# A change to a kernel

A Trainium2 kernel in raw Bass. Each change is traced through the code before it is run; then its result is given, and at the end why.

## The inputs

From the reference program:

~~~python
kernel_name = 'mk_decoder_postln_d2_seqx_r8_7ba2c5'
~~~

The reference program's inputs, by name, type and shape:

~~~text
x: float32 [4, 256, 128]
ctx_512: float32 [4, 1601, 64]
L0_attn_Wq: float32 [128, 128]
L0_attn_bq: float32 [128]
L0_attn_Wk: float32 [128, 128]
L0_attn_bk: float32 [128]
L0_attn_Wv: float32 [128, 128]
L0_attn_bv: float32 [128]
L0_attn_Wo: float32 [128, 128]
L0_attn_bo: float32 [128]
L0_xattn_Wk: float32 [128, 128]
L0_xattn_bk: float32 [128]
L0_xattn_Wq: float32 [128, 128]
L0_xattn_bq: float32 [128]
L0_xattn_Wv: float32 [128, 128]
L0_xattn_bv: float32 [128]
L0_xattn_Wck: float32 [64, 128]
L0_xattn_bck: float32 [128]
L0_xattn_Wcq: float32 [128, 128]
L0_xattn_bcq: float32 [128]
L0_xattn_Wcv: float32 [64, 128]
L0_xattn_bcv: float32 [128]
L0_xattn_Wp: float32 [128, 128]
L0_xattn_bp: float32 [128]
L0_ffn_Wg: float32 [8, 128]
L0_ffn_W1: float32 [8, 256, 128]
L0_ffn_b1: float32 [8, 256]
L0_ffn_W2: float32 [8, 256, 128]
L0_ffn_b2: float32 [8, 256]
L0_ffn_W3: float32 [8, 128, 256]
L0_ffn_b3: float32 [8, 128]
L1_attn_w_in: float32 [128, 256]
L1_attn_b_in: float32 [256]
L1_attn_w_gx: float32 [8, 32, 16]
L1_attn_b_gx: float32 [128]
L1_attn_w_ga: float32 [8, 32, 16]
L1_attn_b_ga: float32 [128]
L1_attn_a_real_param: float32 [128]
L1_attn_a_imag_param: float32 [128]
L1_attn_w_out: float32 [256, 128]
L1_attn_b_out: float32 [128]
L1_xattn_Wq: float32 [128, 128]
L1_xattn_bq: float32 [128]
L1_xattn_Wk: float32 [64, 128]
L1_xattn_bk: float32 [128]
L1_xattn_Wv: float32 [64, 128]
L1_xattn_bv: float32 [128]
L1_ffn_w1_w: float32 [512, 128]
L1_ffn_w1_s: float32 [512]
L1_ffn_w2_w: float32 [512, 128]
L1_ffn_w2_s: float32 [512]
L1_ffn_h1_w: float32 [512, 512]
L1_ffn_h1_s: float32 [512]
L1_ffn_h2_w: float32 [512, 512]
L1_ffn_h2_s: float32 [512]
L1_ffn_w3_w: float32 [128, 512]
L1_ffn_w3_s: float32 [128]
~~~

## The kernel

This version passes the check below. Parts that the changes do not touch are left out, as marked.

~~~python
from contextlib import ExitStack
import numpy as np
import concourse.bass as bass
from concourse import mybir
ALU = mybir.AluOpType
ACT = mybir.ActivationFunctionType
AX = mybir.AxisListType
F32 = mybir.dt.float32
BF16 = mybir.dt.bfloat16
F32R = mybir.dt.float32r
U32 = mybir.dt.uint32
NB, TQ, C = 4, 256, 128
T = NB * TQ
H, HD = 16, 8
TK, CC = 1601, 64
NKT = (TK + 127) // 128
KLAST = TK - 128 * (NKT - 1)
NG = H // 4
NU = NB * NG
NST = NKT + 2
ROWS = 6 * HD
PROWS = 2 * ROWS
KROWS = PROWS + 4
VW = HD + 1
E, DFF = 8, 256
HID = 512
CH = 512
# ... lines 28 to 32 left out
SLOTS = 3
# ... lines 34 to 36 left out
ROUND12 = 3072.0
PI = float(np.pi)
def columns_of(tensor, widths):
    at, views = 0, []
    for w in widths:
        views.append(tensor[:, at:at + w])
        at += w
    return views
def reciprocals(dve, den, part, done):
    dve.reciprocal(den[:, 1, :], den[:, 0, :]).then_inc(done, 1)
    dve.wait_ge(done, 1)
    dve.tensor_copy(part[:, 0, :], den[:, 1, :]).then_inc(done, 1)
    dve.wait_ge(done, 2)
    dve.tensor_tensor(den[:, 2, :], den[:, 1, :], part[:, 0, :], ALU.subtract).then_inc(done, 1)
    dve.wait_ge(done, 3)
    dve.tensor_copy(part[:, 1, :], den[:, 2, :]).then_inc(done, 1)
    dve.wait_ge(done, 4)
    dve.tensor_tensor(part[:, 2, :], den[:, 2, :], part[:, 1, :], ALU.subtract).then_inc(done, 1)
def decoder_program(nc, a, out):
    persistent = ExitStack()
    with persistent:
        def keep(name, shape, dt=F32):
            return persistent.enter_context(nc.sbuf_tensor(name, shape, dt))
        first_sems = ExitStack()
        sem_owner = [first_sems]
        first_named = []
        def sems(stack, *names):
            made = [sem_owner[0].enter_context(nc.semaphore(n)) for n in names]
            if sem_owner[0] is first_sems:
                first_named.extend(made)
            return made
        X = keep("X", [C, T])
        R = keep("R", [C, T])
        base = keep("base", [128, a["base"].shape[1]])
        mean_out, averager, ident, biases = columns_of(base, [C, C, 128, len(BIAS_COLUMNS)])
        ctx_t = keep("ctx_t", [128, NB, TK])
        col = {n: biases[:, i:i + 1] for i, n in enumerate(BIAS_COLUMNS)}
        kc_scr = nc.dram_tensor("kc_scr", [3, NB, 128, TK], BF16).ap()
        xs_scr = {n: nc.dram_tensor(f"{n}_scr", [6, NB, 128, TQ], BF16).ap() for n in ("ks", "qs", "qc")}
        vc_scr = nc.dram_tensor("vc_scr", [NB, NG, 128, NKT * 4 * VW], F32).ap()
        vs_scr = nc.dram_tensor("vs_scr", [NB, NG, 128, 2 * 4 * VW], F32).ap()
        exp_scr = nc.dram_tensor("exp_scr", [E, 2, 128, 3 * DFF], F32).ap()
        comb_scr = nc.dram_tensor("comb_scr", [E, T], F32).ap()
        def ln_parts(stack, tag, psum_c, psum_v, r_ready, apart=False):
            sq = stack.enter_context(nc.sbuf_tensor(f"{tag}_sq", [C, T], F32))
            lnv = stack.enter_context(nc.sbuf_tensor(f"{tag}_ln", [C, T], F32))
            rstd = stack.enter_context(nc.sbuf_tensor(f"{tag}_rstd", [C, T], F32))
            centred, squared, var_ready, lnv_ready, rstd_ready, x_ready = sems(
                stack, *[f"{tag}_{n}" for n in ("centred", "squared", "var", "lnv", "rstd", "x")])
            def pe(c):
                nc.tensor.wait_ge(r_ready, c + 1)
                nc.tensor.matmul(psum_c[:, c, :], mean_out, R[:, c * CH:(c + 1) * CH],
                                 start=True, stop=True).then_inc(centred, 1)
            def pe2(c):
                nc.tensor.wait_ge(squared, c + 1)
                nc.tensor.matmul(psum_v[:, c, :], averager, sq[:, c * CH:(c + 1) * CH],
                                 start=True, stop=True).then_inc(var_ready, 1)
            def act(c):
                nc.scalar.wait_ge(centred, c + 1)
                nc.scalar.activation(sq[:, c * CH:(c + 1) * CH], psum_c[:, c, :], ACT.Square).then_inc(squared, 1)
            def act_log(c):
                s = slice(c * CH, (c + 1) * CH)
                nc.scalar.wait_ge(var_ready, c + 1)
                nc.scalar.activation(lnv[:, s], psum_v[:, c, :], ACT.Ln, bias=col["eps"]).then_inc(lnv_ready, 1)
            def act_exp(c):
                s = slice(c * CH, (c + 1) * CH)
                nc.scalar.wait_ge(lnv_ready, c + 1)
                nc.scalar.activation(rstd[:, s], lnv[:, s], ACT.Exp, scale=-0.5).then_inc(rstd_ready, 1)
            def dve(c):
                s = slice(c * CH, (c + 1) * CH)
                nc.vector.wait_ge(rstd_ready, c + 1)
                nc.vector.tensor_tensor(X[:, s], psum_c[:, c, :], rstd[:, s], ALU.mult).then_inc(x_ready, 1)
            def act2(c):
                act_log(c)
                act_exp(c)
            parts = pe, pe2, act, act2, dve, x_ready
            return (*parts, act_log, act_exp) if apart else parts
        up_w = [[keep(f"up_{part}{s}", [128, 2 * DFF], F32R) for part in ("high", "low")] for s in range(2)]
        down_w = [[keep(f"down_{part}{s}", [128, DFF], F32R) for part in ("high", "low")] for s in range(2)]
        exp_bias = [keep(f"exp_bias{s}", [128, 2 * (DFF // 128)]) for s in range(2)]
# ... lines 117 to 135 stand in the diff
        persistent.enter_context(slots_scope)
        def slot(name, shape, dt):
            return slots_scope.enter_context(nc.sbuf_tensor(name, shape, dt))
        kc = [slot(f"kc{s}", [128, 2, TK], BF16) for s in range(SLOTS)]
        ks = [slot(f"ks{s}", [128, 2, TQ], BF16) for s in range(SLOTS)]
        qq = [slot(f"qq{s}", [128, 2, 2, 2, TQ], BF16) for s in range(SLOTS)]
        vv = [slot(f"vv{s}", [128, NST, 4 * VW], F32) for s in range(SLOTS)]
        ident_b = slot("ident_b", [128, 128], BF16)
        mask_kq = slot("mask_kq", [128, 128], BF16)
        mask_qk = slot("mask_qk", [128, 128], BF16)
        slot_in = [persistent.enter_context(nc.semaphore(f"slot_in{s}")) for s in range(SLOTS)]
        filled = persistent.enter_context(nc.semaphore("filled"))
        ld_masks, v_out, w_out = (persistent.enter_context(nc.semaphore(n)) for n in ("ld_masks", "v_out", "w_out"))
        j_out = [persistent.enter_context(nc.semaphore(f"j_out{n}")) for n in ("0", "1", "_x")]
        with ExitStack() as st:
            def sb(name, shape, dt=F32):
                return st.enter_context(nc.sbuf_tensor(name, shape, dt))
            att_w = sb("att_w", [128, a["att_w"].shape[1]])
            wq0, wk0, wv0, wo0, bv0, half_neg, neg_col = columns_of(att_w, [C] * 6 + [1])
            proj_w = sb("proj_w", [128, a["proj_w"].shape[1]])
            wck, wx_ks, wx_qs, wx_qc, wcv, wv_x, bv_x = columns_of(proj_w, [C] * 4 + [H * VW] * 3)
            masks_f = sb("masks_f", [128, 2, 128])
            qt = sb("qt", [C, T])
            kt = sb("kt", [C, T])
            qsq = sb("qsq", [C, T])
            ksq = sb("ksq", [C, T])
            ksum = sb("ksum", [128, 8])
            v0 = sb("v0", [128, 8, C + 1])
            e1 = sb("e1", [128, 2, 2 * TQ])
            p0 = sb("p0", [128, NB, 2 * TQ])
            rden = sb("rden", [128, 8])
            o_tok = qt[:].rearrange("p (t n) -> p t n", t=8)
            o_chan = kt
            hi = sb("hi", [C, 2, TK], BF16)
            mid = sb("mid", [C, 2, TK], BF16)
            low = sb("low", [C, 2, TK], BF16)
            x_parts = [sb(f"x_{n}", [C, 3, T], BF16) for n in ("hi", "mid", "low")]
            rem = sb("rem", [C, 2, 512])
            vst = sb("vst", [128, 2, NG, NKT, 4 * VW])
            vss = sb("vss", [128, NB, NG, 2, 4 * VW])
            ps = st.enter_context(nc.psum_tensor("ps1", [128, 8, 512], F32))
            (ld_att, ld_base, ld_proj, ld_x, cleared, ones_set, masks_b) = sems(
                st, "ld_att", "ld_base", "ld_proj", "ld_x", "cleared", "ones_set", "masks_b")
            ld_ctx = sems(st, *[f"ld_ctx{b}" for b in range(NB)])
            (g_qk, g_qk_sb, g_sq, g_ksum, g_ksum_sb, g_v, g_v_sb, g_s, g_e1, g_p, g_o, g_rden, g_otok, g_t, g_ochan,
             g_wo, g_r) = sems(st, *[f"g_{n}" for n in (
                 "qk", "qk_sb", "sq", "ksum", "ksum_sb", "v", "v_sb", "s", "e1", "p", "o", "rden", "otok", "t", "ochan",
                 "wo", "r")])
            (j_ps, j_hi, j_rem, j_mid, c_low, x_low, v_ps, v_sb) = sems(
                st, "j_ps", "j_hi", "j_rem", "j_mid", "c_low", "x_low", "v_ps", "v_sb")
            groups = [("kc", 0), ("kc", 1), ("ks", "bks"), ("qs", "bqs"), ("qc", "bqc"), ("kc", 2), ("kc", 3)]
            wx = {"ks": wx_ks, "qs": wx_qs, "qc": wx_qc}
            pieces = []
            for gi, (kind, _) in enumerate(groups):
                width = TK if kind == "kc" else T
                pieces += [(gi, c0, min(512, width - c0)) for c0 in range(0, width, 512)]
            last_piece = [max(j for j, p in enumerate(pieces) if p[0] == gi) for gi in range(len(groups))]
            is_ctx = [groups[p[0]][0] == "kc" for p in pieces]
            def parts_of(j):
                gi, c0, w = pieces[j]
                if is_ctx[j]:
                    return [buf[:, groups[gi][1] % 2, c0:c0 + w] for buf in (hi, mid, low)]
                return [buf[:, gi - 2, c0:c0 + w] for buf in x_parts]
            def wait_parts_left(engine, j):
                if is_ctx[j] and groups[pieces[j][0]][1] >= 2:
                    engine.wait_ge(j_out[groups[pieces[j][0]][1] % 2], 16 * 3)
            def lows(j):
                return (c_low if is_ctx[j] else x_low), sum(is_ctx[i] == is_ctx[j] for i in range(j + 1))
            ctx_values = {b: [(b, t0, min(3, NKT - t0)) for t0 in range(0, NKT, 3)] for b in range(NB)}
            values_order = [*ctx_values[0], *ctx_values[1], *[("x", b) for b in range(NB)], *ctx_values[2], *ctx_values[3]]
            def values_done(b):
                return 1 + max(n for n, v in enumerate(values_order) if v[0] == b)
            X_VALUES = 1 + max(n for n, v in enumerate(values_order) if v[0] == "x")
            by_chunk = ps[:, 4:8, :].rearrange("p (c k) n -> p c k n", k=2)
            pe_ln, pe_ln2, act_ln, act_ln2, dve_ln, x_ready = ln_parts(st, "ln1", by_chunk[:, :, 0], by_chunk[:, :, 1], g_r)
            with nc.Block() as block:
                def parts_out(sp, gi):
                    kind, j = groups[gi][0], last_piece[gi]
                    sp.wait_ge(j_hi, j + 1)
                    sp.wait_ge(j_mid, j + 1)
                    sp.wait_ge(*lows(j))
                    if kind == "kc":
                        b = groups[gi][1]
                        for part, src in enumerate((hi, mid, low)):
                            sp.dma_start(kc_scr[part, b], src[:, b % 2, :]).then_inc(j_out[b % 2], 16)
                    else:
                        for r in range(6):
                            src = x_parts[(KPART if kind == "ks" else QPART)[r]]
                            sp.dma_start(xs_scr[kind][r].rearrange("b p t -> p b t"),
                                         src[:, gi - 2, :].rearrange("p (b t) -> p b t", b=NB)).then_inc(j_out[2], 16)
                @block.sync
                def _(sp):
# ... lines 228 to 234 stand in the diff
                    sp.wait_ge(w_out, 16)
# ... lines 236 to 242 stand in the diff
                    pool.memset(vst[:, :, :, NKT - 1, :], 0.0).then_inc(cleared, 1)
                    pool.wait_ge(cleared, 1)
                    for s in range(SLOTS):
                        pool.memset(qq[s][:], 0.0).then_inc(filled, 1)
                        pool.wait_ge(filled, 3 * s + 1)
                        pool.memset(kc[s][PROWS:128], 1.0).then_inc(filled, 1)
                        pool.wait_ge(filled, 3 * s + 2)
                        pool.memset(ks[s][PROWS:128], 1.0).then_inc(filled, 1)
                        pool.wait_ge(filled, 3 * s + 3)
                        if s == 0:
                            pool.wait_ge(ld_base, 16)
                            pool.wait_ge(ld_masks, 16)
                            for i, (dst, src) in enumerate(((ident_b, ident), (mask_kq, masks_f[:, 0, :]),
                                                            (mask_qk, masks_f[:, 1, :]))):
                                pool.tensor_copy(dst[:], src).then_inc(masks_b, 1)
                                pool.wait_ge(masks_b, i + 1)
                    def low_part(j):
                        wait_parts_left(pool, j)
                        pool.wait_ge(j_mid, j + 1)
                        pool.tensor_tensor(parts_of(j)[2], rem[:, j % 2, 0:pieces[j][2]], parts_of(j)[1],
                                           ALU.subtract).then_inc(c_low, 1)
                    def values_out(b):
                        pool.wait_ge(v_sb, values_done(b))
                        pool.dma_start(vc_scr[b].rearrange("g p n -> p g n"),
                                       vst[:, b % 2].rearrange("p g t n -> p g (t n)")).then_inc(v_out, 16)
                    for gi, (kind, b) in enumerate(groups):
                        if kind == "kc":
                            for j in range(last_piece[gi] - 3, last_piece[gi] + 1):
                                low_part(j)
                            values_out(b)
                        elif kind == "ks":
                            pool.wait_ge(v_sb, X_VALUES)
                            pool.dma_start(vs_scr.rearrange("b g p n -> p (b g) n"),
                                           vss[:].rearrange("p b g t n -> p (b g) (t n)")).then_inc(w_out, 16)
                    pool.wait_ge(v_out, 16 * NB)
                @block.tensor
                def _(pe):
                    def keys(j):
                        gi, c0, w = pieces[j]
                        kind, b = groups[gi]
                        if j >= 2:
                            pe.wait_ge(j_rem, j - 1)
                        if kind == "kc":
                            pe.wait_ge(ld_ctx[b], 16)
                            pe.matmul(ps[:, j % 2, 0:w], wck, ctx_t[:, b, c0:c0 + w], start=True, stop=True).then_inc(j_ps, 1)
                        else:
                            pe.wait_ge(x_ready, c0 // CH + 1)
                            pe.matmul(ps[:, j % 2, 0:w], wx[kind], X[:, c0:c0 + w], start=True, stop=True).then_inc(j_ps, 1)
                    def values(n):
                        if n >= 2:
                            pe.wait_ge(v_sb, n - 1)
                        b, t0, count = values_order[n] if values_order[n][0] != "x" else (values_order[n][1], None, 2)
                        w = H * VW
                        if t0 is not None:
                            pe.wait_ge(ld_ctx[b], 16)
                        for i in range(count):
                            if t0 is None:
                                last = pe.matmul(ps[:, 2 + n % 2, i * w:(i + 1) * w],
                                                 X[:, (2 * b + i) * 128:(2 * b + i + 1) * 128], wv_x, start=True, stop=True)
                            else:
                                t = t0 + i
                                k = 128 if t < NKT - 1 else KLAST
                                last = pe.matmul(ps[0:k, 2 + n % 2, i * w:(i + 1) * w],
                                                 ctx_t[:, b, t * 128:t * 128 + k], wcv, start=True, stop=True)
                        last.then_inc(v_ps, 1)
                    def scores(b):
                        q = slice(b * TQ, (b + 1) * TQ)
                        for t in range(2):
                            o = ps[:, 4 + b, t * TQ:(t + 1) * TQ]
                            pe.matmul(o, kt[:, b * TQ + t * 128:b * TQ + (t + 1) * 128], qt[:, q],
                                      start=True, stop=False)
                            last = pe.matmul(o, half_neg, qsq[:, q], start=False, stop=True)
                        last.then_inc(g_s, 1)
                    def attend(b):
                        pe.wait_ge(g_p, b + 1)
                        for i in range(2):
                            for t in range(2):
                                last = pe.matmul(ps[:, 4 + b, i * (C + 1):(i + 1) * (C + 1)],
                                                 p0[:, b, t * TQ + i * 128:t * TQ + (i + 1) * 128], v0[:, 2 * b + t, :],
                                                 start=(t == 0), stop=(t == 1))
                        last.then_inc(g_o, 1)
                    def turn(c):
                        pe.wait_ge(g_otok, 2 * c + 2)
                        for i in range(4):
                            last = pe.transpose(ps[:, 4 + 2 * c, i * 128:(i + 1) * 128], o_tok[:, 4 * c + i, :], ident)
                        last.then_inc(g_t, 1)
                    def project(c):
                        pe.wait_ge(g_ochan, c + 1)
                        pe.matmul(ps[:, 5 + 2 * c, :], wo0, o_chan[:, c * CH:(c + 1) * CH],
                                  start=True, stop=True).then_inc(g_wo, 1)
                    pe.wait_ge(ld_x, 16)
                    pe.wait_ge(ld_att, 16)
                    for i, w in enumerate((wq0, wk0)):
                        for c in range(NCH):
                            pe.matmul(ps[:, 4 + 2 * i + c, :], w, X[:, c * CH:(c + 1) * CH],
                                      start=True, stop=True).then_inc(g_qk, 1)
                    for t in range(8):
                        last = pe.matmul(ps[:, 2 + t // 4, (t % 4) * C:(t % 4 + 1) * C],
                                         X[:, t * 128:(t + 1) * 128], wv0, start=True, stop=True)
                        if t % 4 == 3:
                            last.then_inc(g_v, 1)
                    pe.wait_ge(ld_proj, 16)
                    pe.wait_ge(ones_set, 1)
                    keys(0)
                    keys(1)
                    pe.wait_ge(g_v_sb, 2)
# ... lines 349 to 353 left out
                    values(0)
                    pe.wait_ge(g_ksum_sb, 1)
                    for b in range(1, NB):
                        scores(b)
                        values(b)
# ... lines 359 to 362 left out
                    values(4)
# ... lines 364 to 367 left out
                    values(5)
# ... lines 369 to 371 left out
                    values(6)
# ... lines 373 to 375 left out
                    values(7)
# ... lines 377 to 379 left out
                    values(8)
                    pe_ln2(1)
                    keys(7)
                    values(9)
                    for i in range(4):
                        keys(8 + i)
                        values(10 + i)
                    keys(12)
                    keys(13)
                    for i in range(4):
                        keys(14 + i)
                        values(14 + i)
                    values(18)
                    for i in range(4):
                        keys(18 + i)
                        values(19 + i)
                    values(23)
                @block.scalar
                def _(act):
# ... lines 399 to 413 left out
                    def high(j):
                        gi, c0, w = pieces[j]
                        kind, b = groups[gi]
# ... lines 417 to 466 left out
                    parts_out(act, 5)
                    parts_out(act, 6)
                @block.vector
                def _(dve):
# ... lines 471 to 477 left out
                    def rest(j):
                        gi, c0, w = pieces[j]
                        kind, b = groups[gi]
# ... lines 481 to 494 left out
                    def values(n):
# ... lines 496 to 502 left out
                        b, t0, count = values_order[n]
                        k = 128 if t0 + count < NKT else KLAST
                        if t0 == 0 and b >= 2:
                            dve.wait_ge(v_out, 32)
                        if n == 4:
                            dve.wait_ge(cleared, 1)
                        dve.tensor_copy(vst[0:k, b % 2, :, t0:t0 + count, :], ps[0:k, 2 + n % 2, 0:count * H * VW].rearrange(
# ... lines 510 to 527 left out
                    for n in range(4):
                        values(n)
# ... lines 530 to 533 left out
                    values(4)
                    divide(2)
                    divide(3)
                    values(5)
                    residual(0)
                    rest(4)
                    values(6)
                    residual(1)
                    rest(5)
                    values(7)
                    rest(6)
                    dve_ln(0)
                    values(8)
                    dve_ln(1)
                    rest(7)
                    values(9)
                    for i in range(6):
# ... lines 551 to 553 left out
                        if i < 4:
                            values(10 + i)
                    low_part(13)
                    for i in range(4):
                        rest(14 + i)
                        values(14 + i)
                    values(18)
                    for i in range(4):
                        rest(18 + i)
                        values(19 + i)
                    values(23)
# ... lines 565 to 573 left out
        with ExitStack() as st:
            def sb(name, shape, dt=F32):
                return st.enter_context(nc.sbuf_tensor(name, shape, dt))
# ... lines 577 to 595 left out
            HALVES = 2 * NST
# ... lines 597 to 599 left out
            with nc.Block() as block:
# ... lines 601 to 623 left out
                def _(sp):
                    def max_rows(s):
                        for e in range(2):
                            for part in range(2):
                                at = PROWS + 2 * e + part
                                sp.dma_start(qq[s][at:at + 1, e, :, :, :].rearrange("o k j (t q) -> o (k j t) q", t=2),
                                             mrow[s][8 * e:8 * e + 8, part, :]).then_inc(max_in[s], 16)
                    def step(i, u):
                        sp.wait_ge(av_done, i * (3 * NST) + (P_FREE + NST * u))
                        load_unit(sp, i * 3 + (u + 2), (u + 2) % SLOTS)
                        sp.wait_ge(mrow_ready, i * 3 + (u + 2))
                        max_rows((u + 1) % SLOTS)
                    load_unit(sp, 1, 1)
                    for s in range(2):
                        sp.wait_ge(j_out[s], 16 * 6)
# ... lines 639 to 654 left out
                def _(pe):
                    pe.sem_inc(av_done, P_FREE)
                    def score_half(s, k, base):
                        j, e, t = k // 8, (k // 4) % 2, (k // 2) % 2
                        pe.wait_ge(s1_read, base[0] + (base[1] + k + 1))
                        q = qq[s][0:PROWS, e, 0, j, t * 128:(t + 1) * 128]
# ... lines 661 to 664 left out
                        else:
                            pe.matmul(s1[:, 2, :], q, kc[s][0:PROWS, j, 1024:1536], start=True, stop=True)
                            pe.matmul(s1[:, 3, 0:TK - 1536], q, kc[s][0:PROWS, j, 1536:TK], start=True, stop=True)
                            qs_ = qq[s][0:PROWS, e, 1, j, t * 128:(t + 1) * 128]
# ... lines 669 to 672 left out
                    def scores_t(s, t, j, base):
# ... lines 674 to 676 left out
                        if t < NKT:
                            m = 128 if t < NKT - 1 else KLAST
                            last = pe.matmul(s2[0:m, bank, :].rearrange("p (e q) -> p e q", e=2), kc[s][0:KROWS, j, t * 128:t * 128 + m],
                                             qq[s][0:KROWS, :, 0, j, :],
                                             start=True, stop=True)
                        else:
                            q0 = 128 * (t - NKT)
                            w = TQ - q0
                            pe.matmul(s2[:, bank, 0:2 * w].rearrange("p (e q) -> p e q", e=2),
                                      ks[s][0:KROWS, j, q0:q0 + 128], qq[s][0:KROWS, :, 1, j, q0:TQ],
# ... lines 687 to 691 left out
                    def outputs(s, t, base):
                        pe.wait_ge(exp_done, base[0] + (base[1] + S2_FREE + 2 * t + 2))
                        k = KLAST if t == NKT - 1 else 128
                        kind, q0 = (0, 0) if t < NKT else (1, 128 * (t - NKT))
                        for hh in range(4):
                            last = pe.matmul(o_ps[32 * hh:32 * hh + VW, kind * TQ + q0:(kind + 1) * TQ],
                                             vv[s][0:k, t, hh * VW:(hh + 1) * VW],
                                             prob[0:k, t % 3, 2 * (hh % 2) + hh // 2, q0:TQ],
                                             start=t in (0, NKT), stop=t in (NKT - 1, NST - 1))
                        last.then_inc(av_done, 1)
                    def unit(i, u, n=None):
# ... lines 703 to 712 left out
                        for t in range(NST):
                            if t + 1 < NST:
# ... lines 715 to 720 left out
                            if t + 1 < NST:
# ... lines 722 to 750 left out
                def _(act):
                    act.preload_act_table_set(EXP_LN)
                    act.sem_inc(exp_done, S2_FREE)
                    def unit(i, u):
                        for k in range(HALVES):
                            t, half = k // 2, k % 2
                            if half == 0:
                                act.wait_ge(av_done, i * (3 * NST) + (u * NST + t + 1))
                            act.wait_ge(s2_ready, i * (3 * HALVES) + (u * HALVES + k + 1))
                            p = KLAST if t == NKT - 1 else 128
                            q0 = 0 if t < NKT else 128 * (t - NKT)
# ... lines 762 to 765 left out
                        act.wait_ge(av_done, i * (3 * NST) + (P_FREE + (u + 1) * NST))
# ... lines 767 to 812 left out
def emit_rest(nc, a, out, keep, sems, ln_parts, X, R, ctx_t, col, o_all, scopes, later, rden_rows, rden_in, experts, b3,
# ... lines 814 to 817 left out
        for part in range(2):
# ... lines 819 to 822 left out
        for part in range(2):
            src = parts_of_all[part, bass.ds(e, 1), :, 2 * DFF:].rearrange("o p n -> (o p) n")
            sp.dma_start(down_w[s][part][:].bitcast(F32), src).then_inc(down_in[s], 16)
    with ExitStack() as st:
        def sb(name, shape, dt=F32):
            return st.enter_context(nc.sbuf_tensor(name, shape, dt))
# ... lines 829 to 964 left out
    with ExitStack() as st:
        def sb(name, shape, dt=F32):
            return st.enter_context(nc.sbuf_tensor(name, shape, dt))
# ... lines 968 to 984 left out
        with nc.Block() as block:
# ... lines 986 to 1016 left out
            def _(pe):
# ... lines 1018 to 1026 left out
                def up(i, s, k):
# ... lines 1028 to 1031 left out
                    for m in range(2):
                        at = m * DFF + f * 128
                        last = passes(ps[:, 2 * m + k % 2, :], [w[:, at:at + 128] for w in up_w[s]],
# ... lines 1035 to 1091 left out
            def _(dve):
                dve.sem_inc(hv_done, GV_FREE)
                for c in range(NCH):
                    at = slice(c * CH, (c + 1) * CH)
                    dve.tensor_copy(xa[0][:, at], X[:, at]).then_inc(x_split, 1)
                    dve.wait_ge(x_split, 2 * c + 1)
                    dve.tensor_tensor(xa[1][:, at], X[:, at], xa[0][:, at], ALU.subtract).then_inc(x_split, 1)
# ... lines 1099 to 1128 left out
    with ExitStack() as st:
        def sb(name, shape, dt=F32):
            return st.enter_context(nc.sbuf_tensor(name, shape, dt))
        win, wgate, wout, carry = (later[n] for n in ("win", "wgate", "wout", "carry"))
        names = ("xre", "xim", "gx", "ga", "mag", "nrm", "tau", "tk", "thi", "tlo", "chi", "clo", "s", "c", "sn", "cs",
                 "t1", "t2", "t3", "t4")
        v = {n: sb(f"r_{n}", [C, T]) for n in names}
        v.update(t5=v["thi"], t6=v["tlo"], sq=v["ga"], carry=carry)
# ... lines 1137 to 1144 left out
        with nc.Block() as block:
# ... lines 1146 to 1223 left out
            def _(dve):
# ... lines 1225 to 1245 left out
                times("t1", "tau", "tk", ALU.subtract)
                step(lambda w: dve.tensor_scalar(w["thi"], w["t1"], ROUND12, ROUND12, ALU.add, ALU.subtract))
# ... lines 1248 to 1252 left out
                times("tlo", "t1", "thi", ALU.subtract)
# ... lines 1254 to 1256 left out
                times("t1", "chi", "tk", ALU.subtract)
                times("tau", "t1", "clo", ALU.add)
# ... lines 1259 to 1262 left out
                step(lambda w: dve.tensor_tensor(w["t1"], w["xre"], w["cs"], ALU.mult),
# ... lines 1264 to 1267 left out
                times("t1", "t1", "t2", ALU.add)
                times("t3", "t3", "t4", ALU.subtract)
                step(lambda w: dve.tensor_tensor_scan(w["xre"], w["mag"], w["t1"], 0.0, ALU.mult, ALU.add))
                step(lambda w: dve.tensor_tensor_scan(w["xim"], w["mag"], w["t3"], 0.0, ALU.mult, ALU.add))
                times("t1", "xre", "cs")
# ... lines 1273 to 1275 left out
                times("t3", "t1", "t2", ALU.subtract)
# ... lines 1277 to 1285 left out
    with ExitStack() as st:
        def sb(name, shape, dt=F32):
            return st.enter_context(nc.sbuf_tensor(name, shape, dt))
# ... lines 1289 to 1314 left out
        PAIRS = (NKT + 1) // 2
        with nc.Block() as block:
# ... lines 1317 to 1333 left out
            def _(pe):
# ... lines 1335 to 1365 left out
                def scores_t(b, p):
# ... lines 1367 to 1369 left out
                    at = slice(b * TQ, (b + 1) * TQ)
                    if 2 * p + 1 < NKT:
                        pe.matmul(s2[:, k % 2, :].rearrange("p (i q) -> p i q", i=2), pick[:],
                                  shift[:, at].unsqueeze(1).to_broadcast([128, 2, TQ]), start=True, stop=False,
                                  skip_group_check=True)
                    else:
                        pe.matmul(s2[0:KLAST, k % 2, 0:TQ], pick[:, 0:KLAST], shift[:, at], start=True, stop=False,
                                  skip_group_check=True)
                    for t in range(2 * p, min(2 * p + 2, NKT)):
                        m = 128 if t < NKT - 1 else KLAST
                        for part in (qk_high, qk_low):
                            last = pe.matmul(s2[0:m, k % 2, (t % 2) * TQ:(t % 2 + 1) * TQ],
                                             ctx_2[:, b, t * 128:t * 128 + m], part[:, at], start=False,
                                             stop=(part is qk_low), skip_group_check=True)
                    last.then_inc(s2_ready, 1)
                def outputs(b, p):
                    k = b * PAIRS + p
                    pe.wait_ge(exp_done, k + 1)
                    for t in range(2 * p, min(2 * p + 2, NKT)):
                        m = 128 if t < NKT - 1 else KLAST
                        last = pe.matmul(o_ps[0:CC + 1, 0:TQ], ctx_k[0:m, b, t, :], prob[0:m, k % 3, t % 2, :],
                                         start=(t == 0), stop=(t == NKT - 1))
# ... lines 1392 to 1420 left out
            def _(act):
# ... lines 1422 to 1424 left out
                for b in range(NB):
                    for p in range(PAIRS):
# ... lines 1427 to 1430 left out
                        m, w = (128, 2 * TQ) if p < PAIRS - 1 or NKT % 2 == 0 else (KLAST, TQ)
# ... lines 1432 to 1441 left out
            def _(dve):
                dve.memset(osb[:], 0.0)
                for c in range(NCH):
                    at = slice(c * CH, (c + 1) * CH)
                    dve.wait_ge(qk_ps, c + 1)
                    dve.tensor_copy(qk_high[:, at], s1[:, 2 + c, :]).then_inc(qk_part, 1)
                    dve.wait_ge(qk_part, c + 1)
                    dve.tensor_tensor(qk_low[:, at], s1[:, 2 + c, :], qk_high[:, at], ALU.subtract).then_inc(qk_sb, 1)
# ... lines 1450 to 1462 left out
                def row(b):
                    at = slice(b * TQ, (b + 1) * TQ)
# ... lines 1465 to 1467 left out
                    dve.tensor_copy(shift[0:33, at], fin[0:33, 0:TQ]).then_inc(row_high, 1)
                    dve.wait_ge(row_high, b + 1)
                    dve.tensor_tensor(shift[32:33, at], fin[32:33, 0:TQ], shift[32:33, at], ALU.subtract).then_inc(row_sb, 1)
# ... lines 1471 to 1490 left out
    with ExitStack() as st:
        def sb(name, shape, dt=F32):
            return st.enter_context(nc.sbuf_tensor(name, shape, dt))
# ... lines 1494 to 1510 left out
        with nc.Block() as block:
# ... lines 1512 to 1588 left out
            def _(dve):
                for c in range(NCH):
                    at = slice(c * CH, (c + 1) * CH)
                    dve.tensor_copy(xa[0][:, at], X[:, at]).then_inc(x_split, 1)
                    dve.wait_ge(x_split, 2 * c + 1)
                    dve.tensor_tensor(xa[1][:, at], X[:, at], xa[0][:, at], ALU.subtract).then_inc(x_split, 1)
# ... lines 1595 to 1625 left out
def laid_out(i):
# ... lines 1627 to 1633 left out
    ctx_k = np.zeros((128, NB, NKT, CC + 1), f4)
    for t in range(NKT):
# ... lines 1636 to 1720 left out
~~~

## The check

Each version is built for the chip and then run in the instruction-level simulator with its race detector on. The run must end, and the outputs must be finite and agree with the reference within bounds. A version can fail by a data race, a semaphore race, a deadlock, NaN or inf, wrong values, a read of memory that it has not written, or a refusal by the build. The simulator fills memory that was never written with NaN and refuses most reads of bytes that still belong to an earlier tile. The race detector takes semaphore waits and drains, with what follows from them, as order. Queue order serves between TensorE's matmuls and transposes, except in the row-tile case below; on another engine it does not order a compute instruction's write after an earlier compute instruction's read, whatever the distance. It also counts as data races, when nothing orders them, two engines on one PSUM bank and 32-partition quadrant, reads included; two matmuls from different row tiles of one tiling mode into one bank and quadrant; and two Pool instructions in which different Q7 cores both read or both write the same 16 partitions, the cores being counted from each operand's start partition. A wait on an engine's compute instruction covers its earlier compute instructions. Most reads of SBUF or PSUM bytes last written under another tensor's name are refused, padding included.

## Change 1, to the kernel above

~~~diff
--- before.py
+++ after.py
@@ -117,19 +117,19 @@
         up_in, down_in = ([persistent.enter_context(nc.semaphore(f"{n}_in{s}")) for s in range(2)] for n in ("up", "down"))
         b3 = keep("b3", [E, C])
         SLOT_INC = 16 * 14
-        def load_unit(sp, n, s):
+        def load_unit(sp, n, s, of_context=True, of_x=True):
             keys = kc_scr.rearrange("q b (g m) t -> q (b g) m t", g=NG)
             for e in range(2):
                 at = ROWS * e
-                for part, r0, copies in ((0, 0, 3), (1, 3, 2), (2, 5, 1)):
+                for part, r0, copies in ((0, 0, 3), (1, 3, 2), (2, 5, 1)) if of_context else ():
                     src = keys[part, bass.ds(n, 1), 16 * e:16 * e + 16, :].rearrange("o (c j) t -> (o c) (j t)", j=2)
                     sp.dma_start(kc[s][at + HD * r0:at + HD * (r0 + copies)],
                                  src.unsqueeze(0).to_broadcast([copies, HD, 2 * TK])).then_inc(slot_in[s], 16)
                 for dst, name in ((ks[s][at:at + ROWS], "ks"), (qq[s][at:at + ROWS, e, 0], "qc"),
-                                  (qq[s][at:at + ROWS, e, 1], "qs")):
+                                  (qq[s][at:at + ROWS, e, 1], "qs")) if of_x else ():
                     src = xs_scr[name].rearrange("r b (g m) t -> r (b g) m t", g=NG)[:, bass.ds(n, 1), 16 * e:16 * e + 16, :]
                     sp.dma_start(dst, src.rearrange("r o (c j) t -> r (o c) (j t)", j=2)).then_inc(slot_in[s], 16)
-            for t0, t1, values in ((0, NKT, vc_scr), (NKT, NST, vs_scr)):
+            for t0, t1, values in [(0, NKT, vc_scr)] * of_context + [(NKT, NST, vs_scr)] * of_x:
                 src = values.rearrange("b g p n -> (b g) p n")[bass.ds(n, 1)].rearrange("o p n -> (o p) n")
                 sp.dma_start(vv[s][:, t0:t1, :].rearrange("p t n -> p (t n)"), src).then_inc(slot_in[s], 16)
         slots_scope = ExitStack()
@@ -228,7 +228,12 @@
                     sp.dma_start(X[:], a["x_t"]).then_inc(ld_x, 16)
                     sp.dma_start(att_w[:], a["att_w"]).then_inc(ld_att, 16)
                     sp.dma_start(base[:], a["base"]).then_inc(ld_base, 16)
-                    for gi in range(5):
+                    parts_out(sp, 0)
+                    sp.wait_ge(filled, 3)
+                    sp.wait_ge(v_out, 16)
+                    sp.wait_ge(j_out[0], 16 * 3)
+                    load_unit(sp, 0, 0, of_x=False)
+                    for gi in range(1, 5):
                         parts_out(sp, gi)
                     sp.wait_ge(filled, 3 * SLOTS)
                     sp.wait_ge(v_out, 32)
@@ -236,7 +241,7 @@
                     for s in range(2):
                         sp.wait_ge(j_out[s], 16 * 3)
                     sp.wait_ge(j_out[2], 16 * 18)
-                    load_unit(sp, 0, 0)
+                    load_unit(sp, 0, 0, of_context=False)
                 @block.gpsimd
                 def _(pool):
                     pool.dma_start(masks_f[:], a["masks"]).then_inc(ld_masks, 16)
~~~

### Trace

1. The hunks in order.
   - `load_unit` gains `of_context` and `of_x`. The first guards the three kc copies per `e` and the `vc_scr` copy. The second guards the ks, qc and qs copies and the `vs_scr` copy.
   - In the first block's `sync` queue, `parts_out(sp, 0)` is split from the loop. Then come waits `filled >= 3`, `v_out >= 16`, `j_out[0] >= 48`, a context-only load of unit 0 into slot 0, and `parts_out` for groups 1 to 4.
   - The old final `load_unit(sp, 0, 0)` becomes x-only.

2. Count on `slot_in[0]`. The context part issues 3 copies for each of two `e`, plus one values copy: 7 DMAs. The x part issues 3 for each of two `e`, plus one: 7. The sum 14 equals `SLOT_INC = 16 * 14`. `[(0, NKT, vc_scr)] * of_context + [...] * of_x` yields one or two tuples, since True and False multiply as 1 and 0. A default call yields both tuples in the old order, so other calls are unaltered.

3. Destinations of the early load. Rows: ROWS = 48 and `at` is 0 or 48. For `at` = 0 the copies cover 0:24, 24:40 and 40:48; for `at` = 48 they end at 96 = PROWS. The Pool memset covers `kc[s][PROWS:128]`, rows 96 to 127, so the two are disjoint. `vv[0][:, 0:13, :]` has no other writer in the printed first block. The slots are allocated in `slots_scope` before the first stage's `st` tensors and stay live, so no first-stage tensor overlays them. No write conflict appears at these destinations.

4. Is `filled >= 3` exact? Pool increments `filled` three times for s = 0 (qq, kc, ks), each followed by its own wait: 1, 2, 3. The increment to 4 comes from the same engine after those waits. No other increment can supply the first three. The qq x-rows, written by the late load, still stand behind `filled, 3 * SLOTS` = 9. Closed by the chain of Pool waits.

5. Source kc. Unit n = 0 reads `kc_scr[part, 0]`, heads 0 to 31. `parts_out(sp, 0)` issues three DMAs, each `.then_inc(j_out[0], 16)`, total 48. Could group 5 (context 2, same semaphore through `b % 2`) supply part of the 48? `wait_parts_left` for b >= 2 demands `j_out[0] >= 48` before buffer 0 is overwritten, and `low_part` on Pool shows it; `parts_out(act, 5)` needs group 5's lows. Group 5's increments therefore follow all 48. Group 1 uses `j_out[1]`. Closed by `wait_parts_left`.

6. Can the new waits stall SP for ever? `v_out >= 16` needs `values_out(0)`, which needs low parts 0 to 3 and `v_sb >= values_done(0)`. With NKT = 13 each context has 5 value steps, so this is 5, reached after PE's `values(4)`. X, att_w and base are issued by SP before the waits. The proj and ctx loads are not in SP's printed list; their issuing lines are not printed. Of the postponed stores, `parts_out` 1 to 4, the printed waits on them are `j_out[1] >= 48` for context 3 and the later block's waits. Neither feeds `v_sb` = 5. No cycle shows.

7. Source vc, and who increments `v_out`. The Pool line is `pool.dma_start(vc_scr[b]...).then_inc(v_out, 16)`, once per b, all on one semaphore. Running the Pool loop:
   - gi = 0: low parts 0 to 3, then `values_out(0)`, increment 16.
   - gi = 1: low parts 4 to 7, then `v_sb >= 10`, then `values_out(1)`, another 16.
   - gi = 2: wait on X values, `w_out` store.
   - gi = 5: context 2, third DMA.

   The question is whether `v_out >= 16` can be met by anything but DMA 0.

8. Test: what lies between `values_out(0)` and `values_out(1)`? The Pool waits are on `j_mid` up to 8 and `v_sb` 10. Neither depends on DMA 0's completion. DVE's `values(n)` waits on `v_out` only under `if t0 == 0 and b >= 2`; context 1 uses `vst[:, 1]`, so steps 5 to 9 need no such wait. PE's `values(9)` waits on `v_sb`. SP's new wait feeds nothing in this chain. So DMA 1 may be issued while DMA 0 is in flight. The Trainium skill states in DMA: Bandwidth & Descriptors that a DMA's 16 counts come from independently finishing engines, that two DMAs in flight on one semaphore can pass a wait meant for the first, and that one queue does not order their completion. The increments of DMA 0 and DMA 1 can both meet `sp.wait_ge(v_out, 16)`. This is not closed.

9. Contrast with the kept waits. `v_out >= 32` on SP and DVE needs both DMA 0 and DMA 1. The third DMA cannot be counted there, since context 2's values in `vst` start behind DVE's `v_out, 32`. Those are exact; the value 16 is an intermediate one. The consequence is that the early load's `vc_scr[0]` read through `vv[0][:, 0:13, :]` is also not soundly ordered after DMA 0's write. That is the same fault seen as data.

10. Remaining places. The repeated `j_out[s] >= 48` and `j_out[2] >= 16 * 18` remain: 3 x groups of 6 DMAs are 18. The x-only load reads `xs_scr` and `vs_scr` after `j_out[2]` and `w_out`. It writes `vv[0][:, 13:15]`, disjoint from 0:13, and the ks and qq rows, disjoint from kc. These hold.

11. Weighing. One fault stands: an intermediate threshold on `v_out` while a second DMA on the same semaphore is unordered with the first. It exists by structure, whatever the timing. The ambiguous wait precedes the DRAM read it was meant to protect, so the semaphore fault should be reported first, with a data race on `vc_scr` as the lesser alternative. The numerical result might still be right on a likely schedule, but the race detector is on. The forecast is a semaphore race at `sp.wait_ge(v_out, 16)`.

Verdict before the run: it fails with a semaphore race (chance of passing: 8 in 100).

### Result

The version failed with a semaphore race.

~~~text
SemaphoreRace: Pool (I-167) increments semaphore 109:v_out from 16 to 32 and is not ordered after SP (I-63)'s wait for it >= 16, which can be met by Pool (I-157) (incremented it to 16) and also by this update: on hardware the wait may pass after either.
~~~

## Trying a fix

Steps 7 and 8 found it: I-157 and I-167 are the DMAs of `values_out(0)` and `values_out(1)`, and I-63 is `sp.wait_ge(v_out, 16)`. A repair must order the second increment after the first; Pool's own wait before reissuing does so and keeps SP's early load.

~~~diff
--- before.py
+++ after.py
@@ -269,4 +269,6 @@
                     def values_out(b):
                         pool.wait_ge(v_sb, values_done(b))
+                        if b:
+                            pool.wait_ge(v_out, 16 * b)
                         pool.dma_start(vc_scr[b].rearrange("g p n -> p g n"),
                                        vst[:, b % 2].rearrange("p g t n -> p g (t n)")).then_inc(v_out, 16)
~~~

Pool now issues DMA `b` only after the previous `16 * b` counts have arrived, so the increment to 32 follows the increments that SP's wait counts. The same order holds for the third and fourth DMAs. DMA 0 needs nothing from SP's later stores, so no cycle appears, and all totals stay the same. The remaining risk is a second fault in the early load into slot 0 or in a left-out wait on `slot_in[0]`, which the semaphore race may have hidden. Chance of passing: 88 in 100.

The patched version passed the check.

The run confirms the order of the `v_out` stores in the simulator; the patched version was not run on a chip. The patch cures the fault but adds more order than needed: `b == 2` already follows DVE's wait for 32, and no printed line needs the wait for 48 at `b == 3`. Stores 0 and 1, and 2 and 3, no longer overlap. A semaphore of its own for context 0's store would avoid this. So the sentence before the patch, that a repair must order the second increment after the first, is too strict: the separate semaphore would do, and so would ordering the second increment after SP's wait.

## Why change 1 failed

The deciding rule is in the Trainium skill's DMA page: a DMA's 16 increments come from engines that finish independently, so two DMAs in flight on one semaphore can together reach 16 before the first has landed. Before the change the lowest wait, 32, needed both stores, and DVE's wait for 32 held back the third. By that page a chip could be harmed too: the early load could fetch bytes of `vc_scr[0]` not yet written (not run).

The trace in hindsight. The forecast was right, and by the right cause: steps 7 and 8 decided it, finding no wait on `v_out` between the two stores. Step 5 is false in "heads 0 to 31": H is 16, and with NG = 4 the unit covers channel rows 0 to 31, which are four heads of 8. Step 6 is false in "the printed waits on them are `j_out[1] >= 48` for context 3 and the later block's waits": SP's own first block also waits on `j_out[s]` for 48 and `j_out[2]` for 16 * 18. Neither touches the finding. Step 6's absence of a cycle rested partly on left-out lines; the patched version, which keeps the early load, ran to its end and settles that doubt. The `vc_scr` read of step 9 is covered there by the same added wait.

To carry over. When a change adds a wait at a lower value on a semaphore shared by several DMAs, check that every increment which the wait does not count is ordered either after the wait or after the increments that the wait counts.
